# A change to a kernel

A Trainium2 kernel in Tile for eight cores. Each change is traced through the code before it is run; then its result is given, and at the end why.

## The inputs

From the reference program:

~~~python
kernel_name = 'mk_prb_d1_jaxref_r8_3ff0d7'
~~~

The reference program's inputs, by name, type and shape, before any split over the cores:

~~~text
L0_attn_x: bfloat16 [2, 1024, 128]
L0_attn_Wq: bfloat16 [128, 128]
L0_attn_bq: bfloat16 [128]
L0_attn_Wk: bfloat16 [128, 32]
L0_attn_bk: bfloat16 [32]
L0_attn_Wv: bfloat16 [128, 32]
L0_attn_bv: bfloat16 [32]
L0_attn_Wo: bfloat16 [128, 128]
L0_attn_bo: bfloat16 [128]
L0_ffn_Wg: bfloat16 [8, 128]
L0_ffn_W1: bfloat16 [8, 256, 128]
L0_ffn_b1: bfloat16 [8, 256]
L0_ffn_W2: bfloat16 [8, 256, 128]
L0_ffn_b2: bfloat16 [8, 256]
L0_ffn_W3: bfloat16 [8, 128, 256]
L0_ffn_b3: bfloat16 [8, 128]
~~~

## The kernel

This version passes the check below.

~~~python
import math
import numpy as np
import concourse.bass as bass
import concourse.tile as tile
from concourse import mybir
from concourse.libnrt import (
    PhysicalAddress,
    get_dma_mask_from_physical,
    logical_to_physical_core_id,
)
BF = mybir.dt.bfloat16
F32 = mybir.dt.float32
F16 = mybir.dt.float16
U32 = mybir.dt.uint32
AF = mybir.ActivationFunctionType
OP = mybir.AluOpType
EPS = 1e-5
BIG = -30000.0
def input_shard_spec():
    return {"L0_attn_x": ("core_a", None, None)}
def _bf(a):
    import ml_dtypes
    return np.ascontiguousarray(a).astype(ml_dtypes.bfloat16)
def _constants():
    ident = np.eye(128, dtype=np.float32)
    permq = np.zeros((128, 4, 4, 32), np.float32)
    permk = np.zeros((128, 4, 32), np.float32)
    for g in range(4):
        for d in range(8):
            for j in range(4):
                col = (4 * g + j) * 8
                for s, src in enumerate((d, d ^ 1, d, d ^ 1)):
                    permq[col + src, j, g, s * 8 + d] = 1.0
            for s, src in enumerate((d, d, d ^ 1, d ^ 1)):
                permk[g * 8 + src, g, s * 8 + d] = 1.0
    imask = np.zeros((4, 32, 4, 32), np.float32)
    for n in range(32):
        imask[:, n, :, n] = 1.0
    blob = np.concatenate(
        [
            ident,
            permq.reshape(128, 512),
            permk.reshape(128, 128),
            imask.reshape(128, 128),
            np.tile(np.arange(8, dtype=np.float32)[None], (128, 1)),
        ],
        axis=1,
    )
    maskt = np.zeros((4, 4, 32, 128), np.float32)
    for c in range(4):
        for n in range(32):
            for p in range(128):
                if p > 4 * n + c:
                    maskt[c, :, n, p] = BIG
    maskt = maskt.reshape(4, 128, 128)
    freq = np.exp(-(np.arange(0, 8, 2, dtype=np.float32) / 8) * np.log(np.float32(10000.0))).astype(np.float32)
    def tables(pos, kind):
        ang = pos[None, :].astype(np.float32) * freq[:, None]
        cos, sin = np.cos(ang), np.sin(ang)
        out = np.zeros((4, 4, 8, len(pos)), np.float32)
        for s in range(4):
            rot = (s % 2 == 1) if kind == "q" else (s >= 2)
            for d in range(8):
                if rot:
                    out[:, s, d] = (-sin if d % 2 == 0 else sin)[d // 2]
                else:
                    out[:, s, d] = cos[d // 2]
        return out.reshape(128, len(pos))
    csk = tables(np.arange(1024), "k").astype(np.float16)
    csq = np.stack([tables(np.arange(256) * 4 + c, "q") for c in range(4)]).astype(np.float16)
    return _bf(blob), _bf(maskt), csk, csq
def kernel(tc: tile.TileContext, ins: dict, outs: list) -> None:
    nc = tc.nc
    A = lambda k: ins["L0_attn_" + k]
    Fn = lambda k: ins["L0_ffn_" + k]
    out = outs[0]
    blob_d, maskt_d, csk_d, csq_d = [nc.inline_tensor(a, name=f"kc{i}") for i, a in enumerate(_constants())]
    SC = 1.0 / math.sqrt(8.0)
    ET = mybir.EngineType
    with (
        tc.sbuf_pool(name="c", bufs=1) as cp,
        tc.sbuf_pool(name="p", bufs=3) as pp,
        tc.psum_pool(name="sc", bufs=3) as scp,
        tc.psum_pool(name="o", bufs=1) as op_,
        tc.psum_pool(name="y", bufs=1) as yp,
        tc.tile_pool(name="d", bufs=1, space=bass.MemoryType.DRAM) as dp,
    ):
        def T(shape, dt, name):
            return cp.tile(shape, dt, name=name)
        def S2(name, shape=(128, 2, 512), dt=F32):
            return scp.tile(list(shape), dt, name=name, tag="sc")
        def mm(o, lhsT, rhs, start, stop):
            nc.tensor.matmul(o, lhsT, rhs, start=start, stop=stop, skip_group_check=True)
        xq = T([128, 2, 128], BF, "xq")
        xk = T([128, 2, 4, 128], BF, "xk")
        blob = T([128, 904], BF, "blob")
        maskt = T([128, 128], BF, "maskt")
        csk = T([128, 1024], F16, "csk")
        csq = T([128, 256], F16, "csq")
        vec1 = T([128, 128], BF, "vec1")
        wq = T([128, 128], BF, "wq")
        wk = T([128, 32], BF, "wk")
        wv = T([128, 32], BF, "wv")
        wo = T([128, 128], BF, "wo")
        bcol = T([128, 2], BF, "bcol")
        rows = T([1, 160], BF, "rows")
        b3 = T([8, 128], BF, "b3")
        w1t = T([128, 1, 2048], BF, "w1t")
        w2t = T([128, 1, 2048], BF, "w2t")
        w3t = T([128, 2, 1024], BF, "w3t")
        wz = T([128, 512], BF, "wz")
        mhalf = T([128, 4], F32, "mhalf")
        ones = T([1, 128], BF, "ones")
        vaug = T([128, 8, 4, 9], BF, "vaug")
        gath = T([128, 2, 2, 512], BF, "gath")
        PD = {(i, gp): T([128, 8, 128], BF, f"PD{i}{gp}") for i in (1, 2, 3) for gp in range(2)}
        ident = blob[:, 0:128]
        permq = blob[:, 128:640]
        permk = blob[0:32, 640:768]
        imask = blob[:, 768:896]
        iota8 = blob[:, 896:904]
        with tc.manual_schedule(engines={ET.PE, ET.Activation, ET.DVE, ET.Pool, ET.SP}):
            nc.vector.memset(wz[:], 0.0)
            nc.vector.memset(vec1[:], 0.0)
            nc.vector.memset(ones[:], 1.0)
            nc.vector.memset(mhalf[:], -0.5)
            scr = T([1, 2], F32, "scr")
            nc.vector.memset(scr[:], 0.0)
            x4 = A("x")[0].rearrange("(t p r) d -> p t (r d)", t=2, p=128, r=4)
            nc.sync.dma_start(out=blob[:], in_=blob_d[:, :])
            c_ac = nc.scalar.partition_id() % 4
            nc.scalar.dma_start(out=xq[:], in_=x4[:, :, bass.ds(c_ac * 128, 128)])
            nc.sync.dma_start(out=xk[:, 0].rearrange("p r d -> p (r d)"), in_=x4[:, 0, :])
            nc.gpsimd.dma_start(out=wk[:], in_=A("Wk")[:, :])
            nc.sync.dma_start(out=wq[:], in_=A("Wq")[:, :])
            nc.sync.dma_start_transpose(out=w1t[:], in_=Fn("W1")[:, :, :].rearrange("e f h -> (e f) h"))
            nc.scalar.activation(scr[:, 0:1], scr[:, 1:2], AF.Silu)
            nc.gpsimd.dma_start(out=vec1[0:16, :], in_=Fn("b1")[:, :].rearrange("e (f p) -> (e f) p", p=128))
            nc.gpsimd.dma_start(out=vec1[16:32, :], in_=Fn("b2")[:, :].rearrange("e (f p) -> (e f) p", p=128))
            nc.gpsimd.dma_start(out=vec1[32:40, :], in_=Fn("Wg")[:, :])
            nc.scalar.dma_start(out=csq[:], in_=csq_d[bass.ds(c_ac, 1), :, :].rearrange("o p n -> p (o n)"))
            nc.scalar.dma_start(out=xk[:, 1].rearrange("p r d -> p (r d)"), in_=x4[:, 1, :])
            nc.gpsimd.dma_start(out=bcol[:, 0:1], in_=A("bq")[:].rearrange("(d o) -> d o", o=1))
            nc.gpsimd.dma_start(out=bcol[0:32, 1:2], in_=A("bk")[:].rearrange("(d o) -> d o", o=1))
            nc.scalar.dma_start(out=csk[:], in_=csk_d[:, :])
            nc.scalar.dma_start(out=maskt[:], in_=maskt_d[bass.ds(c_ac, 1), :, :].rearrange("o p n -> p (o n)"))
            nc.gpsimd.dma_start(out=wv[:], in_=A("Wv")[:, :])
            nc.sync.dma_start_transpose(out=w2t[:], in_=Fn("W2")[:, :, :].rearrange("e f h -> (e f) h"))
            nc.sync.dma_start_transpose(out=w3t[:], in_=Fn("W3")[:, :, :].rearrange("e h f -> (e h) f"))
            nc.sync.dma_start(out=rows[:, 32:160], in_=A("bo")[:].rearrange("(o d) -> o d", o=1))
            nc.sync.dma_start(out=wo[:], in_=A("Wo")[:, :])
            nc.sync.dma_start(out=b3[:], in_=Fn("b3")[:, :])
            OB = op_.tile([128, 512], F32, name="OB")
            Y = yp.tile([128, 512], F32, name="Y")
            y = Y[:, 0:256].rearrange("p (t n) -> p t n", t=2)
            def warm(n):
                for _ in range(n):
                    mm(OB[:], wz[:, 0:128], wz[:], True, True)
            def fill(n):
                for _ in range(n):
                    mm(OB[:, 288:512], wz[:, 0:128], wz[:, 0:224], False, False)
            warm(9)
            def ln_stats(x, n, name):
                st = T([128, n, 6], F32, name + "st")
                mv = T([128, n, 2], F32, name + "mv")
                rs = T([128, n], F32, name + "rs")
                for i in range(n):
                    nc.vector.bn_stats(st[:, i, :], x[:, i, :])
                for i in range(n):
                    nc.vector.bn_aggr(mv[:, i, :], st[:, i, :])
                ve = T([128, n], F32, name + "ve")
                nc.vector.tensor_scalar(ve[:], mv[:, :, 1], EPS, None, OP.add)
                nc.gpsimd.tensor_tensor(rs[:], ve[:], mhalf[:, 0:n], OP.pow)
                return mv, rs
            def ln_apply(dst, x, mv, rs, i):
                nc.vector.tensor_scalar(dst, x[:, i, :], mv[:, i, 0:1], rs[:, i : i + 1], OP.subtract, OP.mult)
            xqn = T([128, 2, 128], BF, "xqn")
            xqf = T([128, 2, 128], F32, "xqf")
            xql = T([128, 2, 128], BF, "xql")
            xkn = T([128, 2, 4, 128], BF, "xkn")
            qmv, qrs = ln_stats(xq, 2, "q")
            nc.gpsimd.dma_start(out=rows[:, 0:32], in_=A("bv")[:].rearrange("(o d) -> o d", o=1))
            kmv0, krs0 = ln_stats(xk[:, 0], 4, "k0")
            pw = S2("pw", (128, 2048), BF)
            nc.tensor.transpose(pw[:, 0:128], wq[:], ident)
            nc.tensor.transpose(pw[0:32, 128:256], wk[:], ident)
            warm(2)
            wT = T([128, 128], BF, "wT")
            wkT = T([32, 128], BF, "wkT")
            nc.scalar.copy(wT[:], pw[:, 0:128])
            nc.scalar.copy(wkT[:], pw[0:32, 128:256])
            pw2 = S2("pw2")
            mm(pw2[:, 0, :], wT[:], permq, True, True)
            mm(pw2[:, 1, 0:128], wkT[:], permk, True, True)
            warm(4)
            wqA = T([128, 512], BF, "wqA")
            wkA = T([128, 128], BF, "wkA")
            nc.scalar.copy(wqA[:], pw2[:, 0, :])
            nc.scalar.copy(wkA[:], pw2[:, 1, 0:128])
            for t in range(2):
                ln_apply(xqn[:, t, :], xq, qmv, qrs, t)
            pt = S2("pt", (128, 2048), BF)
            for t in range(2):
                nc.tensor.transpose(pt[:, t * 128 : t * 128 + 128], xqn[:, t, :], ident)
            warm(2)
            xqT = T([128, 256], BF, "xqT")
            nc.scalar.copy(xqT[:], pt[:, 0:256])
            sT = T([128, 8, 512], BF, "sT")
            hT = T([128, 8, 512], BF, "hT")
            h2 = T([128, 8, 512], BF, "h2")
            def expert_mm(o, e, w, first):
                for f in range(2):
                    mm(o[:, f * 256 : f * 256 + 256], w[:, 0, (2 * e + f) * 128 : (2 * e + f + 1) * 128], xqT[:], first and f == 0, f == 1)
            def gate(i):
                g = S2("g")
                for k in range(2):
                    e = 2 * i + k
                    mm(g[:, k, :], vec1[:], ident[:, 2 * e : 2 * e + 2].unsqueeze(2).broadcast_to([128, 2, 256]), True, False)
                    expert_mm(g[:, k, :], e, w1t, False)
                nc.scalar.activation(sT[:, 2 * i : 2 * i + 2, :], g[:], AF.Silu)
            qA = T([128, 4, 256], BF, "qA")
            kA = T([128, 1024], BF, "kA")
            xkT = T([128, 1024], BF, "xkT")
            def q_proj(t, pq):
                pq = pq.rearrange("p (j n) -> p j n", j=4)
                for j in range(4):
                    mm(pq[:, j, :], wqA[:, j * 128 : j * 128 + 128], xqT[:, t * 128 : t * 128 + 128], j == 0, False)
                for j in range(4):
                    mm(pq[:, j, :], permq[:, j * 128 : j * 128 + 128], bcol[:, 0:1].broadcast_to([128, 128]), False, j == 3)
                nc.vector.tensor_tensor(
                    qA[:, :, t * 128 : t * 128 + 128], pq,
                    csq[:, t * 128 : t * 128 + 128].unsqueeze(1).broadcast_to([128, 4, 128]), OP.mult,
                )
            def k_trans(t, pk):
                pk = pk.bitcast(BF).rearrange("p (r n) -> p r n", r=4)
                for r in range(4):
                    nc.tensor.transpose(pk[:, r, 0:128], xkn[:, t, r, :], ident)
                nc.vector.tensor_copy(
                    xkT[:, t * 512 : t * 512 + 512].rearrange("p (n r) -> p r n", r=4), pk[:, :, 0:128]
                )
            def k_proj(t, pk):
                sl = slice(t * 512, t * 512 + 512)
                mm(pk, permk, bcol[0:32, 1:2].broadcast_to([32, 512]), True, False)
                mm(pk, wkA[:], xkT[:, sl], False, True)
                nc.vector.tensor_tensor(kA[:, sl], pk, csk[:, sl], OP.mult)
            def v_proj(t, pv, start):
                pv = pv.rearrange("p (i g d) -> p i g d", i=4, g=4)
                mm(pv, ones[:], rows[:, 0:32].unsqueeze(1).broadcast_to([1, 4, 32]), start, False)
                for i in range(4):
                    mm(pv[:, i, :, :], xkT[:, (4 * t + i) * 128 : (4 * t + i + 1) * 128], wv[:], False, i == 3)
                nc.vector.tensor_copy(vaug[:, 4 * t : 4 * t + 4, :, 0:8], pv)
            for i in range(4):
                ln_apply(xkn[:, 0, i, :], xk[:, 0], kmv0, krs0, i)
            for t in range(2):
                ln_apply(xqf[:, t, :], xq, qmv, qrs, t)
            nc.gpsimd.tensor_tensor(xql[:], xqf[:], xqn[:], OP.subtract)
            gate(0)
            gate(1)
            kq = S2("kq")
            k_trans(0, kq[:, 0, :])
            q_proj(0, kq[:, 1, :])
            gate(2)
            kv = S2("kv")
            k_proj(0, kv[:, 0, :])
            v_proj(0, kv[:, 1, 0:128], True)
            gate(3)
            nc.vector.memset(vaug[:, :, :, 8:9], 1.0)
            for (i, gp), tl in PD.items():
                nc.gpsimd.memset(tl[:, :, 0 : 32 * i], 0.0)
            gout = T([128, 16], F32, "gout")
            top = T([128, 2, 8], F32, "top")
            tix = T([128, 2, 8], U32, "tix")
            tif = T([128, 2, 2], F32, "tif")
            ex = T([128, 2], F32, "ex")
            df = T([128, 2], F32, "df")
            wts = T([128, 2, 2], F32, "wts")
            comb = T([128, 2, 8], F32, "comb")
            cmb2 = T([128, 2, 8], F32, "cmb2")
            combb = T([128, 16], BF, "combb")
            xqTl = T([128, 256], BF, "xqTl")
            wgT = T([128, 8], BF, "wgT")
            b2T = T([128, 16], F32, "b2T")
            combT = T([8, 2, 128], BF, "combT")
            comb_d = dp.tile([8, 256], BF, name="comb_d")
            combB = T([128, 8, 256], BF, "combB")
            def route1(pl):
                pl = pl.bitcast(BF)
                for t in range(2):
                    nc.tensor.transpose(pl[:, t * 128 : t * 128 + 128], xql[:, t, :], ident)
                nc.tensor.transpose(pl[:, 256:384], vec1[:], ident)
                nc.vector.tensor_copy(xqTl[:], pl[:, 0:256])
                nc.vector.tensor_copy(wgT[:], pl[:, 288:296])
                nc.vector.tensor_copy(b2T[:], pl[:, 272:288])
            def route2():
                pg = OB[:, 288:304]
                for t in range(2):
                    for k, xx in enumerate((xqT, xqTl)):
                        mm(pg[:, 8 * t : 8 * t + 8], xx[:, t * 128 : t * 128 + 128], wgT[:], t == 0 and k == 0, t == 1 and k == 1)
                nc.vector.tensor_copy(gout[:], pg)
                for t in range(2):
                    nc.vector.max(top[:, t, :], gout[:, 8 * t : 8 * t + 8])
                    nc.vector.max_index(tix[:, t, :], top[:, t, :], gout[:, 8 * t : 8 * t + 8])
                nc.vector.tensor_copy(tif[:], tix[:, :, 0:2])
                nc.vector.tensor_tensor(df[:], top[:, :, 1], top[:, :, 0], OP.subtract)
                nc.scalar.activation(ex[:], df[:], AF.Exp)
            def route3():
                nc.vector.tensor_scalar(df[:], ex[:], 1.0, None, OP.add)
                nc.vector.reciprocal(wts[:, :, 0], df[:])
                nc.vector.tensor_tensor(wts[:, :, 1], wts[:, :, 0], ex[:], OP.mult)
                for t in range(2):
                    nc.vector.tensor_scalar(comb[:, t, :], iota8, tif[:, t, 0:1], wts[:, t, 0:1], OP.is_equal, OP.mult)
                    nc.vector.tensor_scalar(cmb2[:, t, :], iota8, tif[:, t, 1:2], wts[:, t, 1:2], OP.is_equal, OP.mult)
                nc.vector.tensor_tensor(combb[:].rearrange("p (t e) -> p t e", t=2), comb[:], cmb2[:], OP.add)
                for t in range(2):
                    mm(y[:, t, :], ones[:], rows[:, 32:160], t == 0, False)
                pc = Y[0:8, 256:512].rearrange("e (t n) -> e t n", t=2)
                for t in range(2):
                    mm(pc[:, t, :], combb[:, 8 * t : 8 * t + 8], ident, False, True)
                nc.vector.tensor_copy(combT[:], pc)
                nc.sync.dma_start(out=comb_d[:], in_=combT[:].rearrange("e t n -> e (t n)"))
                nc.sync.dma_start(out=combB[:].rearrange("p e n -> p (e n)"), in_=comb_d[:].rearrange("a b -> (a b)").partition_broadcast(128))
            def k_ln1():
                mv, rs = ln_stats(xk[:, 1], 4, "k1")
                for i in range(4):
                    ln_apply(xkn[:, 1, i, :], xk[:, 1], mv, rs, i)
            def value(i):
                v = S2("vv")
                for k in range(2):
                    expert_mm(v[:, k, :], 2 * i + k, w2t, True)
                for k in range(2):
                    e = 2 * i + k
                    for f in range(2):
                        fs = slice(f * 256, f * 256 + 256)
                        nc.vector.scalar_tensor_tensor(hT[:, e, fs], v[:, k, fs], b2T[:, 2 * e + f : 2 * e + f + 1], sT[:, e, fs], OP.add, OP.mult)
                    nc.gpsimd.tensor_tensor(
                        h2[:, e, :].rearrange("p (f n) -> p f n", f=2),
                        hT[:, e, :].rearrange("p (f n) -> p f n", f=2),
                        combB[:, e, :].unsqueeze(1).broadcast_to([128, 2, 256]),
                        OP.mult,
                    )
            def y_bias():
                for t in range(2):
                    mm(y[:, t, :], combT[:, t, :], b3[:], False, False)
            def down(e):
                for f in range(2):
                    for t in range(2):
                        mm(y[:, t, :], h2[:, e, f * 256 + t * 128 : f * 256 + t * 128 + 128], w3t[:, f, e * 128 : e * 128 + 128], False, False)
            O = OB[:, 0:288].rearrange("p (t h d) -> p t h d", t=2, h=16)
            at = T([128, 2, 16, 8], BF, "at")
            rc = T([128, 2, 16], F32, "rc")
            atT = T([128, 2, 128], BF, "atT")
            fin = T([128, 2, 128], BF, "fin")
            blocks = [(0, 0), (0, 1), (1, 0), (0, 2), (1, 1), (0, 3), (1, 2), (1, 5), (1, 3), (1, 6), (1, 4), (1, 7)]
            nb = len(blocks)
            def qk(i, gps):
                if i >= nb:
                    return
                t, kb = blocks[i]
                d = kb - 4 * t
                q0 = max(0, 32 * d)
                for gp in gps:
                    s = scores[(i, gp)] = S2("s", (128, 2, 4, 128))
                    for gl in range(2):
                        r = 32 * (2 * gp + gl)
                        mm(s[:, gl, :, q0:], kA[r : r + 32, kb * 128 : kb * 128 + 128], qA[r : r + 32, :, t * 128 + q0 : t * 128 + 128], True, d < 0)
                if d >= 0:
                    for gp in gps:
                        for gl in range(2):
                            r = 32 * (2 * gp + gl)
                            mm(scores[(i, gp)][:, gl, :, q0 : q0 + 32], maskt[r : r + 32, :], imask[r : r + 32, :].rearrange("p (j n) -> p j n", j=4), False, True)
            scores = {}
            def exp_(i, gp):
                t, kb = blocks[i]
                d = kb - 4 * t
                q0 = max(0, 32 * d)
                P = PD[(d, gp)] if d >= 1 else pp.tile([128, 8, 128], BF, name="P", tag="P")
                nc.scalar.activation(P[:, :, q0:], scores.pop((i, gp))[:].rearrange("p a b c -> p (a b) c")[:, :, q0:], AF.Exp, scale=SC)
                return P
            def pvm(i, gp, P):
                t, kb = blocks[i]
                for hl in range(8):
                    g = 2 * gp + hl // 4
                    mm(O[:, t, 8 * gp + hl, :], P[:, hl, :], vaug[:, kb, g, :], i == 0 and gp == 0 and hl == 0, kb == 7)
            def norm(t):
                nc.vector.reciprocal(rc[:, t, :], O[:, t, :, 8])
                nc.vector.tensor_tensor(at[:, t], O[:, t, :, 0:8], rc[:, t, :].unsqueeze(2).broadcast_to([128, 16, 8]), OP.mult)
            def proj_a(t):
                pa = S2("pa", (128, 2048), BF)
                nc.tensor.transpose(pa[:, 0:128], at[:, t].rearrange("p h d -> p (h d)"), ident)
                nc.vector.tensor_copy(atT[:, t, :], pa[:, 0:128])
            def proj_b(t):
                mm(y[:, t, :], atT[:, t, :], wo[:], False, True)
                nc.vector.tensor_tensor(fin[:, t, :], y[:, t, :], xq[:, t, :], OP.add)
            V = lambda i: (lambda: value(i))
            D = lambda e: (lambda: down(e))
            def k1_part():
                k1 = S2("k1")
                k_trans(1, k1[:, 0, :])
                k_proj(1, k1[:, 1, :])
                v_proj(1, OB[:, 304:432], False)
            q1 = S2("q1")
            q_proj(1, q1[:, 0, :])
            route1(q1[:, 1, :])
            qk(0, (0, 1))
            route2()
            extra = {
                0: (False, [route3, k_ln1], []),
                1: (True, [V(0)], []),
                2: (True, [k1_part], [y_bias]),
                3: (False, [], []),
                4: (True, [V(1)], [D(0), D(1)]),
                5: (False, [], []),
                6: (True, [V(2)], [lambda: norm(0), D(2), D(3)]),
                7: (False, [], []),
                8: (True, [V(3)], [D(4), D(5)]),
                9: (True, [lambda: proj_a(0)], []),
                10: (False, [D(6)], [D(7)]),
                11: (False, [], []),
            }
            for i in range(nb):
                P0 = exp_(i, 0)
                P1 = exp_(i, 1)
                split, xa, xb = extra[i]
                qk(i + 1, (0,) if split else (0, 1))
                pvm(i, 0, P0)
                for fn in xa:
                    fn()
                if split:
                    qk(i + 1, (1,))
                pvm(i, 1, P1)
                for fn in xb:
                    fn()
            norm(1)
            proj_a(1)
            for t in range(2):
                proj_b(t)
            nc.gpsimd.memset(gath[:], 0.0)
        with tc.collective(replica_groups=[list(range(8))], shared_outs=[gath[:]], sems=1) as cc:
            (recv,) = cc.sems
            for arm in tc.SwitchCoreId([mybir.EngineType.Pool], n=256):
                lg = arm.logical
                r0 = lg - lg % 8
                r = lg % 8
                node = arm.node_id_4
                phys = lambda k: logical_to_physical_core_id(k, node, trn_type="TRN2")
                p0 = PhysicalAddress.from_phys(phys(r0), node_id=node)
                for t in range(2):
                    cc.remote_dma(
                        gath[:, t, r // 4, (r % 4) * 128 : (r % 4) * 128 + 128], fin[:, t, :],
                        remote_sem=recv, pid=p0.pnc, routing_id=p0.rid,
                        dma_engine_mask=get_dma_mask_from_physical(arm.pa.phys, p0.phys),
                    )
                if r == 0:
                    n = sum(bin(get_dma_mask_from_physical(phys(r0 + k), p0.phys)).count("1") for k in range(8))
                    cc.wait_inc(recv, 2 * n, acquire=[gath[:]])
        for t in range(2):
            nc.sync.dma_start(
                out=out[:, 512 * t : 512 * t + 512, :].rearrange("b (p c) d -> p b (c d)", c=4),
                in_=gath[:, t, :, :],
            )
~~~

## The check

Each version is built for the chip and then run in the instruction-level simulator with its race detector on. The run must end, and the outputs must be finite and agree with the reference within bounds. A version can fail by a data race, a semaphore race, a deadlock, NaN or inf, wrong values, a read of memory that it has not written, or a refusal by the build. The simulator fills memory that was never written with NaN and refuses most reads of bytes that still belong to an earlier tile. Tile gives a tile its slot at its first write; tiles of one tag take their slots in the order in which the code first writes them, while other ready work may be reordered; a deadlock over slots is found when the kernel is built.

## Change 1, to the kernel above

~~~diff
--- before.py
+++ after.py
@@ -150,37 +150,38 @@
             nc.sync.dma_start(out=rows[:, 32:160], in_=A("bo")[:].rearrange("(o d) -> o d", o=1))
             nc.sync.dma_start(out=wo[:], in_=A("Wo")[:, :])
             nc.sync.dma_start(out=b3[:], in_=Fn("b3")[:, :])
-            OB = op_.tile([128, 512], F32, name="OB")
-            Y = yp.tile([128, 512], F32, name="Y")
-            y = Y[:, 0:256].rearrange("p (t n) -> p t n", t=2)
+            W = op_.tile([128, 512], F32, name="W", tag="o")
+            def TO(name):
+                return op_.tile([128, 512], F32, name=name, tag="o")
+            def TY(name):
+                return yp.tile([128, 512], F32, name=name, tag="y")
             def warm(n):
                 for _ in range(n):
-                    mm(OB[:], wz[:, 0:128], wz[:], True, True)
-            def fill(n):
-                for _ in range(n):
-                    mm(OB[:, 288:512], wz[:, 0:128], wz[:, 0:224], False, False)
+                    mm(W[:], wz[:, 0:128], wz[:], True, True)
             warm(9)
-            def ln_stats(x, n, name):
-                st = T([128, n, 6], F32, name + "st")
-                mv = T([128, n, 2], F32, name + "mv")
-                rs = T([128, n], F32, name + "rs")
-                for i in range(n):
-                    nc.vector.bn_stats(st[:, i, :], x[:, i, :])
+            def ln_tiles(n, name):
+                return [T([128, n] + sh, F32, name + nm) for nm, sh in (("st", [6]), ("mv", [2]), ("ve", []), ("rs", []))]
+            def ln_bn(x, tl, r):
+                for i in r:
+                    nc.vector.bn_stats(tl[0][:, i, :], x[:, i, :])
+            def ln_rs(tl, n):
+                st, mv, ve, rs = tl
                 for i in range(n):
                     nc.vector.bn_aggr(mv[:, i, :], st[:, i, :])
-                ve = T([128, n], F32, name + "ve")
                 nc.vector.tensor_scalar(ve[:], mv[:, :, 1], EPS, None, OP.add)
                 nc.gpsimd.tensor_tensor(rs[:], ve[:], mhalf[:, 0:n], OP.pow)
-                return mv, rs
-            def ln_apply(dst, x, mv, rs, i):
+            def ln_apply(dst, x, tl, i):
+                mv, rs = tl[1], tl[3]
                 nc.vector.tensor_scalar(dst, x[:, i, :], mv[:, i, 0:1], rs[:, i : i + 1], OP.subtract, OP.mult)
             xqn = T([128, 2, 128], BF, "xqn")
             xqf = T([128, 2, 128], F32, "xqf")
             xql = T([128, 2, 128], BF, "xql")
             xkn = T([128, 2, 4, 128], BF, "xkn")
-            qmv, qrs = ln_stats(xq, 2, "q")
+            lq, lk0, lk1 = ln_tiles(2, "q"), ln_tiles(4, "k0"), ln_tiles(4, "k1")
+            ln_bn(xq, lq, range(2))
+            ln_rs(lq, 2)
+            ln_bn(xk[:, 0], lk0, range(4))
             nc.gpsimd.dma_start(out=rows[:, 0:32], in_=A("bv")[:].rearrange("(o d) -> o d", o=1))
-            kmv0, krs0 = ln_stats(xk[:, 0], 4, "k0")
             pw = S2("pw", (128, 2048), BF)
             nc.tensor.transpose(pw[:, 0:128], wq[:], ident)
             nc.tensor.transpose(pw[0:32, 128:256], wk[:], ident)
@@ -198,7 +199,8 @@
             nc.scalar.copy(wqA[:], pw2[:, 0, :])
             nc.scalar.copy(wkA[:], pw2[:, 1, 0:128])
             for t in range(2):
-                ln_apply(xqn[:, t, :], xq, qmv, qrs, t)
+                ln_apply(xqn[:, t, :], xq, lq, t)
+            ln_rs(lk0, 4)
             pt = S2("pt", (128, 2048), BF)
             for t in range(2):
                 nc.tensor.transpose(pt[:, t * 128 : t * 128 + 128], xqn[:, t, :], ident)
@@ -249,21 +251,24 @@
                 for i in range(4):
                     mm(pv[:, i, :, :], xkT[:, (4 * t + i) * 128 : (4 * t + i + 1) * 128], wv[:], False, i == 3)
                 nc.vector.tensor_copy(vaug[:, 4 * t : 4 * t + 4, :, 0:8], pv)
+            for t in range(2):
+                ln_apply(xqf[:, t, :], xq, lq, t)
+            nc.gpsimd.tensor_tensor(xql[:], xqf[:], xqn[:], OP.subtract)
+            ln_bn(xk[:, 1], lk1, range(3))
             for i in range(4):
-                ln_apply(xkn[:, 0, i, :], xk[:, 0], kmv0, krs0, i)
-            for t in range(2):
-                ln_apply(xqf[:, t, :], xq, qmv, qrs, t)
-            nc.gpsimd.tensor_tensor(xql[:], xqf[:], xqn[:], OP.subtract)
+                ln_apply(xkn[:, 0, i, :], xk[:, 0], lk0, i)
+            ln_bn(xk[:, 1], lk1, range(3, 4))
+            ln_rs(lk1, 4)
             gate(0)
             gate(1)
-            kq = S2("kq")
-            k_trans(0, kq[:, 0, :])
-            q_proj(0, kq[:, 1, :])
             gate(2)
-            kv = S2("kv")
-            k_proj(0, kv[:, 0, :])
-            v_proj(0, kv[:, 1, 0:128], True)
+            k_trans(0, TY("pkt0")[:])
             gate(3)
+            k_proj(0, TO("pk0")[:])
+            q_proj(0, TY("pq0")[:])
+            v_proj(0, TO("pv0")[:, 0:128], True)
+            for i in range(4):
+                ln_apply(xkn[:, 1, i, :], xk[:, 1], lk1, i)
             nc.vector.memset(vaug[:, :, :, 8:9], 1.0)
             for (i, gp), tl in PD.items():
                 nc.gpsimd.memset(tl[:, :, 0 : 32 * i], 0.0)
@@ -292,7 +297,7 @@
                 nc.vector.tensor_copy(wgT[:], pl[:, 288:296])
                 nc.vector.tensor_copy(b2T[:], pl[:, 272:288])
             def route2():
-                pg = OB[:, 288:304]
+                pg = TY("pg")[:, 0:16]
                 for t in range(2):
                     for k, xx in enumerate((xqT, xqTl)):
                         mm(pg[:, 8 * t : 8 * t + 8], xx[:, t * 128 : t * 128 + 128], wgT[:], t == 0 and k == 0, t == 1 and k == 1)
@@ -311,18 +316,12 @@
                     nc.vector.tensor_scalar(comb[:, t, :], iota8, tif[:, t, 0:1], wts[:, t, 0:1], OP.is_equal, OP.mult)
                     nc.vector.tensor_scalar(cmb2[:, t, :], iota8, tif[:, t, 1:2], wts[:, t, 1:2], OP.is_equal, OP.mult)
                 nc.vector.tensor_tensor(combb[:].rearrange("p (t e) -> p t e", t=2), comb[:], cmb2[:], OP.add)
-                for t in range(2):
-                    mm(y[:, t, :], ones[:], rows[:, 32:160], t == 0, False)
-                pc = Y[0:8, 256:512].rearrange("e (t n) -> e t n", t=2)
-                for t in range(2):
-                    mm(pc[:, t, :], combb[:, 8 * t : 8 * t + 8], ident, False, True)
+                pc = TY("pc")[0:8, 0:256].rearrange("e (t n) -> e t n", t=2)
+                for t in range(2):
+                    mm(pc[:, t, :], combb[:, 8 * t : 8 * t + 8], ident, True, True)
                 nc.vector.tensor_copy(combT[:], pc)
                 nc.sync.dma_start(out=comb_d[:], in_=combT[:].rearrange("e t n -> e (t n)"))
                 nc.sync.dma_start(out=combB[:].rearrange("p e n -> p (e n)"), in_=comb_d[:].rearrange("a b -> (a b)").partition_broadcast(128))
-            def k_ln1():
-                mv, rs = ln_stats(xk[:, 1], 4, "k1")
-                for i in range(4):
-                    ln_apply(xkn[:, 1, i, :], xk[:, 1], mv, rs, i)
             def value(i):
                 v = S2("vv")
                 for k in range(2):
@@ -338,13 +337,23 @@
                         combB[:, e, :].unsqueeze(1).broadcast_to([128, 2, 256]),
                         OP.mult,
                     )
+            hold = {}
             def y_bias():
+                yb = hold["Y"] = TY("Y")
+                y = hold["y"] = yb[:, 0:256].rearrange("p (t n) -> p t n", t=2)
+                for t in range(2):
+                    mm(y[:, t, :], ones[:], rows[:, 32:160], t == 0, False)
                 for t in range(2):
                     mm(y[:, t, :], combT[:, t, :], b3[:], False, False)
+            def fill(n):
+                for _ in range(n):
+                    mm(hold["Y"][:, 256:512], wz[:, 0:128], wz[:, 0:256], False, False)
             def down(e):
+                y = hold["y"]
                 for f in range(2):
                     for t in range(2):
                         mm(y[:, t, :], h2[:, e, f * 256 + t * 128 : f * 256 + t * 128 + 128], w3t[:, f, e * 128 : e * 128 + 128], False, False)
+            OB = TO("OB")
             O = OB[:, 0:288].rearrange("p (t h d) -> p t h d", t=2, h=16)
             at = T([128, 2, 16, 8], BF, "at")
             rc = T([128, 2, 16], F32, "rc")
@@ -389,31 +398,28 @@
                 nc.tensor.transpose(pa[:, 0:128], at[:, t].rearrange("p h d -> p (h d)"), ident)
                 nc.vector.tensor_copy(atT[:, t, :], pa[:, 0:128])
             def proj_b(t):
+                y = hold["y"]
                 mm(y[:, t, :], atT[:, t, :], wo[:], False, True)
                 nc.vector.tensor_tensor(fin[:, t, :], y[:, t, :], xq[:, t, :], OP.add)
             V = lambda i: (lambda: value(i))
             D = lambda e: (lambda: down(e))
-            def k1_part():
-                k1 = S2("k1")
-                k_trans(1, k1[:, 0, :])
-                k_proj(1, k1[:, 1, :])
-                v_proj(1, OB[:, 304:432], False)
+            F = lambda n: (lambda: fill(n))
             q1 = S2("q1")
             q_proj(1, q1[:, 0, :])
-            route1(q1[:, 1, :])
+            route1(TY("pl")[:])
             qk(0, (0, 1))
             route2()
             extra = {
-                0: (False, [route3, k_ln1], []),
-                1: (True, [V(0)], []),
-                2: (True, [k1_part], [y_bias]),
-                3: (False, [], []),
-                4: (True, [V(1)], [D(0), D(1)]),
-                5: (False, [], []),
-                6: (True, [V(2)], [lambda: norm(0), D(2), D(3)]),
-                7: (False, [], []),
-                8: (True, [V(3)], [D(4), D(5)]),
-                9: (True, [lambda: proj_a(0)], []),
+                0: (True, [V(0)], [route3]),
+                1: (False, [lambda: k_trans(1, TY("pkt1")[:])], [lambda: k_proj(1, TY("pk1")[:])]),
+                2: (True, [V(1)], [lambda: v_proj(1, OB[:, 304:432], False)]),
+                3: (False, [y_bias], [F(1)]),
+                4: (True, [V(2)], [F(1)]),
+                5: (False, [F(1)], []),
+                6: (True, [V(3)], [D(0), D(1), lambda: norm(0)]),
+                7: (False, [D(2)], []),
+                8: (True, [lambda: proj_a(0)], [D(3), D(4)]),
+                9: (False, [D(5)], []),
                 10: (False, [D(6)], [D(7)]),
                 11: (False, [], []),
             }
~~~

### Trace

1. The hunks, in order.
 - Pool "o" gets tag "o" with W and the later tiles from `TO`. Pool "y" gets tag "y" through `TY`. The fixed OB and Y are gone here, and `warm` now writes W.
 - `ln_stats` is split into `ln_tiles`, `ln_bn` and `ln_rs`; `ln_apply` takes the tile list.
 - The calls for lq and lk0 are reordered, and `ln_rs(lk0, 4)` moves after the xqn applies.
 - xk[:, 1] statistics and xkn[:, 1] applies move ahead of the loop. kq and kv leave tag "sc"; pkt0 and pq0 use "y", pk0 and pv0 use "o".
 - `route2` uses pg from "y". `route3` uses pc from "y" with start=True, and its y bias matmuls are removed. `k_ln1` goes.
 - `y_bias` creates Y in `hold` and takes over the bo bias. `fill` writes Y columns 256:512. OB is now made by `TO("OB")`.
 - `proj_b` reads hold["y"]; k1_part goes; `route1` uses pl from "y".
 - The `extra` table is rewritten: V(0) and route3 both sit in trip 0.

2. PSUM space: "sc" has 3 slots of 2 × 2 KiB = 6 banks, "o" has 1 and "y" has 1. That makes 8 banks of 8, so it fits exactly.

3. Does tag "o" with one slot cycle? First writes in code order are W (warm), pk0, pv0, OB. The last `warm(2)` stands before the gates, so W is finished when pk0 begins. pk0 is last read by the DVE multiply into kA, and pv0 by the DVE copy into vaug. OB's first write is `pvm(0, 0, P0)`, after both. No earlier tile's accessor stands after a later tile's first write, which closes it.

4. Tag "y": the order is pkt0, pq0, pl, pg, pc, pkt1, pk1, Y. Each of the first seven has its DVE read inside the same helper that writes it. `route3` (pc) ends trip 0, k_trans(1) and k_proj(1) are trip 1, and y_bias is trip 3. The last use of each precedes the next first write, so no cycle over this slot.

5. Tag "sc" around the loop start: q1 takes a slot, then s(0,0) and s(0,1). In trip 0, s(1,0) follows q1, whose only reader is the DVE multiply into qA. vv(0) follows s(0,0), read by exp_(0,0); s(1,1) follows s(0,1), read by exp_(0,1). Both exps are issued at the top of the trip, so the slots come free.

6. Accumulation bits. In OB, the start of `i == 0 and gp == 0 and hl == 0` clears the bank's bits; `v_proj(1, OB[:, 304:432], False)` in trip 2 then first touches clear columns and overwrites, as the Trainium skill's PSUM page states for a matmul without first_mm. In Y, `mm(y[:, t, :], ones[:], rows[:, 32:160], t == 0, False)` starts once at t=0; t=1 and fill's columns 256:512 find clear bits. In pc both matmuls start; the second clears bits, not data, and neither accumulates. All three hold.

7. LayerNorm pieces: `ln_tiles` returns st, mv, ve, rs, and `ln_apply` takes tl[1] and tl[3], which are mv and rs. `ln_bn(xk[:, 1], lk1, range(3))` plus `range(3, 4)` cover rows 0 to 3 before `ln_rs(lk1, 4)`. xkn[:, 0] is applied before k_trans(0), and xkn[:, 1] before the loop. rs of lk0 is written before its applies. Names and shapes agree.

8. Operand shapes of the moved projections: `k_trans` bitcasts a [128, 512] fp32 tile to 1024 bf16, r=4, n=256, using 0:128. That matches the former kq half. `k_proj` gets 512 columns and `v_proj` 128. `q_proj` divides 512 into 4 × 128. `pl` reads columns up to 384 of 1024. All legal, each in one bank.

9. hold["Y"] and hold["y"]: y_bias runs in trip 3 as xa, F(1) in trip 3 as xb, the first down in trip 6. The names exist before use. combT, read by y_bias, is written by route3 in trip 0.

10. Who writes what `value` reads, under the new `extra`? Trip 0 is `(True, [V(0)], [route3])`. The loop body runs exp_(0,0), exp_(0,1), qk(1,(0,)), pvm(0,0), then xa, hence value(0); then qk(1,(1,)), pvm(0,1), then xb, hence route3.
 value(0) reads w2t and xqT (written early), b2T (written by route1 before the loop) and sT (gates). It also issues `nc.gpsimd.tensor_tensor(h2[:, e, :] ..., combB[:, e, :]...)` for e = 0 and 1.

11. Is combB written by anything before that? Its only writer is `nc.sync.dma_start(out=combB[:]...)` at the end of route3. route3 is called once, in trip 0's xb, after value(0). The previous table had route3 in trip 0 and V(0) in trip 1, so the old order put the write first. Now the reads of combB for e = 0, 1 come first in the traced order.

12. Could Tile still order the DMA ahead of those reads? Its dependencies follow the access history, so at the read there is no earlier write to wait for; the later DMA becomes a write after a read, and must wait for the multiply. Pool is also listed in `manual_schedule`. The multiply therefore has no way to see the gate weights. combB is a "c" pool tile whose slot comes only at its first write, so the read meets a tile that has neither slot nor contents. This stays open as a failure.

13. Later values: V(1) in trip 2, V(2) in trip 4 and V(3) in trip 6 follow route3, so only experts 0 and 1 are affected. D(0) and D(1) in trip 6 would carry h2 from the bad read into y.

14. Weighing: the tag chains, banks, bits and shapes hold. The read of combB before its sole write is certain on every schedule, being fixed by the order of the trace. The first symptom expected is a read of memory never written, ahead of any NaN reaching the output; a refusal at the build over the same read is a lesser possibility.

Verdict before the run: it reads memory that it has not written, or goes out of bounds (chance of passing: 3 in 100).

### Result

The version read memory that it had not written, or went out of bounds.

~~~text
concourse.bass_interp.WorkerFailure: Worker process crashed during simulation: 1 (exit code 1), 2 (exit code 1), 3 (exit code 1), 4 (exit code 1), 5 (exit code 1), 6 (exit code 1), 7 (exit code 1), 8 (exit code 1)
Worker 1 raised RuntimeError: Attempt to read data for sbuf tensor combB_351 (id: 76) accessed memory that's uninitialized
(The other workers' errors are in this exception's `raised`, and on stderr.)
~~~

## Trying a fix

Step 11 found this fault: the uninitialized read of sbuf tensor `combB_351` is the Pool multiply of `value(0)`, traced before the only DMA into `combB`. `route3` must precede `V(0)`; placing both in trip 0's first list keeps `value(0)` in its new trip.

~~~diff
--- before.py
+++ after.py
@@ -411,5 +411,5 @@
             route2()
             extra = {
-                0: (True, [V(0)], [route3]),
+                0: (True, [route3, V(0)], []),
                 1: (False, [lambda: k_trans(1, TY("pkt1")[:])], [lambda: k_proj(1, TY("pk1")[:])]),
                 2: (True, [V(1)], [lambda: v_proj(1, OB[:, 304:432], False)]),
~~~

The DMA into `combB` is now traced before both Pool multiplies, which must wait for it. Tag "y" keeps its order pg, pc, pkt1, and tag "sc" still sees s(1,0), vv, s(1,1), so no slot cycle or extra bank appears. `route3` needs only results of `route2`. The remaining risk is a second fault hidden in the other moved stages; the later `value`, `y_bias` and `down` calls all follow their inputs. Chance of passing: 90 in 100.

The patched version passed the check.

The run confirms that `route3` ahead of `V(0)` cures the fault (the patched version was not run on a chip). "`route3` needs only results of `route2`" is false: it also reads `iota8` and `ident`. The patch gives up the place of `route3` behind `qk(1, (1,))` and `pvm(0, 1, P1)`, and the matmuls of `value(0)` ahead of it. `[route3, V(0)]` in the second list would also put the write first; no run tested that.

## Why change 1 failed

The deciding rule comes from the code plus the dependency tracking by access history: in straight code, a read of an SBUF tile depends, by that history, only on writes traced before it. Before the change `route3` stood in trip 0 and `V(0)` in trip 1, which gave the multiply a write to wait for.

On a chip (not run) the Pool would likewise multiply by whatever bytes lay there, so experts 0 and 1 would enter `y` with wrong weights: harm, not a checker's objection alone.

The trace in hindsight. The forecast was right, by the right cause. Steps 10 and 11 decided it.

Step 12 is loose where it says "the read meets a tile that has neither slot nor contents": in the simulator the message reads a placed SBUF tensor whose bytes were uninitialized, so there only the contents were missing. Its dependency argument holds. Step 8 is loose where it says `pl` "reads columns up to 384": the transposes write that far, and the copies read only up to column 296; the fit in one bank stands.

The recounted numbers stand: 6 + 1 + 1 = 8 banks, seven "y" tiles before Y, and experts 0 and 1 alone affected. The result settles step 14's doubt: the build accepted the read and the simulator refused it. The slot chains of steps 3 to 5 also stand in the patched version, which passed.

To carry over. When a schedule table is reordered, list the tiles read by each callable that moves earlier, or that has a writer of its inputs moved later, and check that every write it needs is traced before it, down to the first and second list of the same trip.
